# A change to a kernel

A Trainium2 kernel in Tile. Each change is traced through the code before it is run; then its result is given, and at the end why.

## The inputs

The reference program's inputs, by name, type and shape:

~~~text
L0_attn_x: float32 [16, 256, 128]
L0_attn_Wq: float32 [128, 128]
L0_attn_Wk: float32 [128, 128]
L0_attn_Wv: float32 [128, 128]
L0_attn_Wbeta: float32 [64, 128]
L0_attn_bbeta: float32 [64]
L0_attn_Wmix: float32 [64, 128]
L0_attn_bmix: float32 [64]
L0_attn_Wout: float32 [128, 128]
L0_attn_bout: float32 [128]
L0_attn_ln_g: float32 [128]
L0_attn_ln_b: float32 [128]
L0_ffn_Wr: float32 [8, 128]
L0_ffn_W1: float32 [8, 128, 512]
L0_ffn_b1: float32 [8, 512]
L0_ffn_W2: float32 [8, 512, 128]
L0_ffn_b2: float32 [8, 128]
L0_ffn_fw1: float32 [128, 512]
L0_ffn_fb1: float32 [512]
L0_ffn_fw2: float32 [512, 128]
L0_ffn_fb2: float32 [128]
L1_attn_decay: float32 [16]
L1_attn_Wq: float32 [128, 128]
L1_attn_Wv: float32 [128, 128]
L1_attn_Wg: float32 [128, 128]
L1_attn_Wo: float32 [128, 128]
L1_attn_ln_gamma: float32 [128]
L1_attn_ln_beta: float32 [128]
L1_ffn_wqkv: float32 [2, 128, 1536]
L1_ffn_q_scale: float32 [2, 64]
L1_ffn_k_scale: float32 [2, 64]
L1_ffn_wo: float32 [2, 512, 128]
L1_ffn_ln_g: float32 [2, 128]
L1_ffn_ln_b: float32 [2, 128]
L1_ffn_w1: float32 [2, 128, 682]
L1_ffn_b1: float32 [2, 682]
L1_ffn_w2: float32 [2, 341, 128]
L1_ffn_b2: float32 [2, 128]
~~~

## The kernel

This version passes the check below. Parts that the changes do not touch are left out, as marked.

~~~python
from contextlib import ExitStack
import numpy as np
import concourse.bass as bass
import concourse.tile as tile
from concourse import mybir
from concourse._compat import with_exitstack
F32 = mybir.dt.float32
BF16 = mybir.dt.bfloat16
U32 = mybir.dt.uint32
I32 = mybir.dt.int32
AF = mybir.ActivationFunctionType
ALU = mybir.AluOpType
AX = mybir.AxisListType
PSUM = bass.MemoryType.PSUM
P = 128
BATCH = 16
SEQ = 256
D = 128
TOK = BATCH * SEQ
NT = TOK // P
BW = 512
NB = TOK // BW
LN_EPS = 1e-5
NH0, HD0 = 32, 4
BMIN, BMAX = 0.85, 0.9995
DEN_EPS = 1e-6
NE = 8
INTER = 512
NIC = INTER // P
CAP = max(int(1.25 * (TOK * 2 / NE)), 4)
SLOTS = NE * CAP
NOWHERE = 2 * SLOTS
NH1, HD1 = 16, 8
DEPTH = 2
HEADS, DH = 8, 64
WIN = 64
INNER = HEADS * DH
HID = int(D * 4 * 2 / 3)
QK_SCALE = 8.0
NEG = -1e30
FCH = [(0, 128), (128, 128), (256, HID - 256)]
# ... lines 42 to 49 stand in the diff
    return at, n
def _tables():
    f4 = np.float32
    at, n = _layout()
    c = np.zeros((P, n), f4)
    def put(name, a):
        lo, width = at[name]
        c[: a.shape[0], lo : lo + width] = a
    put("ident", np.eye(P, dtype=f4))
    p = np.arange(P)
    same = (p[:, None] // HD0) == (p[None, :] // HD0)
    put("sel", np.concatenate([(same & (p[None, :] % HD0 == cc)) for cc in range(HD0)], 1).astype(f4))
    put("blk", same.astype(f4))
    put("behind", -(p[:, None] > p[None, :]).astype(f4))
    put("rep4", (np.arange(NH0)[:, None] == p[None, :] // HD0).astype(f4))
    put("rep8", (np.arange(NH1)[:, None] == p[None, :] // HD1).astype(f4))
    half = HD0 // 2
    inv = (f4(1.0) / f4(10000.0) ** (np.arange(half, dtype=f4) / f4(half))).astype(f4)
    ang = (np.arange(SEQ, dtype=f4)[:, None] * inv[None, :]).astype(f4)
    cos, sin = np.cos(ang).astype(f4), np.sin(ang).astype(f4)
# ... lines 70 to 72 left out
    hi = np.arange(0, DH, 2, dtype=f4)
# ... lines 74 to 79 left out
    scale = (base[None, :] ** power[:, None]).astype(f4)
    scale = np.concatenate([scale, scale], 1)
    cos, sin = np.cos(fr).astype(f4), np.sin(fr).astype(f4)
    sin = np.concatenate([-sin[:, : DH // 2], sin[:, DH // 2 :]], 1)
    tab = np.stack([cos * scale * f4(QK_SCALE), sin * scale * f4(QK_SCALE), cos / scale, sin / scale])
    put("xpos", tab.reshape(4, 2, P, DH).transpose(2, 0, 1, 3).reshape(P, -1).astype(f4))
    put("desc", np.tile(np.arange(NE, 0, -1, dtype=f4), (P, 1)))
# ... lines 87 to 94 left out
    a = np.concatenate([np.eye(P)] + 4 * [m0] + 4 * [m1], 1)
    return a.astype(ml_dtypes.bfloat16)
@with_exitstack
def tile_kernel(ctx: ExitStack, tc: tile.TileContext, i: dict, out: bass.AP, last: int = 4):
    nc = tc.nc
    pe, dve, act, pool = nc.tensor, nc.vector, nc.scalar, nc.gpsimd
    def mm(o, lhsT, rhs, start=True, stop=True):
        pe.matmul(o, lhsT, rhs, start=start, stop=stop)
    const = ctx.enter_context(tc.tile_pool(name="const", bufs=1))
# ... lines 104 to 122 stand in the diff
    nat["L0_attn_Wbeta"] = load_square("L0_attn_Wbeta", 2 * NH0)
    nat["L0_attn_Wmix"] = load_square("L0_attn_Wmix", 2 * NH0)
# ... lines 125 to 138 stand in the diff
    nc.sync.dma_start(out=fw1, in_=i["L0_ffn_fw1"])
    fw2 = mw.tile([P, NIC, D], F32, name="fw2")
    nc.sync.dma_start(out=fw2, in_=i["L0_ffn_fw2"].rearrange("(c p) d -> p c d", p=P))
    w1 = mw.tile([P, NE, INTER], F32, name="w1")
    w2 = mw.tile([P, NE, NIC, D], F32, name="w2")
    for e in range(NE):
        nc.sync.dma_start(out=w1[:, e, :], in_=i["L0_ffn_W1"][e])
        nc.sync.dma_start(out=w2[:, e, :, :], in_=i["L0_ffn_W2"][e].rearrange("(c p) d -> p c d", p=P))
    brow = mw.tile([(NE + 1) * NIC, P], F32, name="brow")
    act.dma_start(out=brow[0 : NE * NIC, :], in_=i["L0_ffn_b1"].rearrange("e (c p) -> (e c) p", p=P))
    act.dma_start(out=brow[NE * NIC :, :], in_=i["L0_ffn_fb1"].rearrange("(c p) -> c p", p=P))
    b2row = mw.tile([NE + 1, D], F32, name="b2row")
    act.dma_start(out=b2row[0:NE, :], in_=i["L0_ffn_b2"])
# ... lines 152 to 161 stand in the diff
    for l in range(DEPTH):
        r = 2 + 8 * l
        act.dma_start(out=vrow[r : r + 1, :], in_=i["L1_ffn_ln_g"][l : l + 1, :])
        act.dma_start(out=vrow[r + 1 : r + 2, :], in_=i["L1_ffn_ln_b"][l : l + 1, :])
        for part in range(2):
            for ci, (lo, w) in enumerate(FCH):
                q = r + 2 + 3 * part + ci
                act.dma_start(
                    out=vrow[q : q + 1, 0:w],
                    in_=i["L1_ffn_b1"][l : l + 1, part * HID + lo : part * HID + lo + w],
                )
    eps = const.tile([P, 1], F32, name="eps")
    pool.memset(eps, LN_EPS)
    deneps = const.tile([P, 1], F32, name="deneps")
    pool.memset(deneps, DEN_EPS)
    halfc = const.tile([P, 1], F32, name="halfc")
    pool.memset(halfc, 0.5)
    ones = const.tile([P, P], F32, name="ones")
    pool.memset(ones, 1.0)
    xs = tc.dram_tile([SLOTS, D], F32, name="xs")
    ys = tc.dram_tile([SLOTS, D], F32, name="ys")
    zeros = mw.tile([P, 8 * D], F32, name="zeros")
    pool.memset(zeros, 0.0)
    for lo in range(0, SLOTS, 8 * P):
# ... lines 186 to 188 left out
    def stats(mv, n, *parts):
        st = small.tile([P, len(parts), 6], F32, tag="bnst", name="bnst", bufs=4)
        for q, a in enumerate(parts):
            dve.bn_stats(st[:, q, :], a)
        dve.bn_aggr(mv[:, n, :], st.rearrange("p a b -> p (a b)"))
    def rstd(mv, n=NT):
        r = small.tile([P, n], F32, tag="rstd", name="rstd")
        act.activation(r, mv[:, :, 1], AF.Sqrt, bias=eps)
        dve.reciprocal(r, r)
        return r
    def normalize(eng, o, a, mv, r, n):
        eng.tensor_scalar(o, a, mv[:, n, 0:1], r[:, n : n + 1], ALU.subtract, ALU.mult)
    def transposed(ps, name, n=P):
        t = ps.tile([P, BW], F32, tag="tr", name="wtr")
        pe.transpose(t[:, :n], nat[name], ident[:n, :n])
        return t[:, :n]
    with ExitStack() as c:
        ap = c.enter_context(tc.tile_pool(name="a_big", bufs=1))
        wk = c.enter_context(tc.tile_pool(name="a_wk", bufs=2))
        pp = c.enter_context(tc.tile_pool(name="a_pp", bufs=3, space=PSUM))
        nd = c.enter_context(tc.tile_pool(name="a_nd", bufs=3, space=PSUM))
        tr = c.enter_context(tc.tile_pool(name="a_tr", bufs=2, space=PSUM))
        wt = {}
        def new_w(name):
            wt[name] = ap.tile([P, P], F32, name="w_" + name)
            return wt[name]
        for name, key in (("L0_attn_Wq", "q"), ("L0_attn_Wk", "k")):
# ... lines 216 to 245 left out
        t = tr.tile([P, BW], F32, tag="tr", name="btr")
# ... lines 247 to 249 left out
        mv = ap.tile([P, NT, 2], F32, name="mv")
# ... lines 251 to 257 left out
        sel = con("sel").rearrange("p (c q) -> p c q", c=HD0)
        def wtile(tag, bufs=2):
            return wk.tile([P, BW], F32, tag=tag, name=tag, bufs=bufs)
        mv2 = ap.tile([P, NT, 2], F32, name="mv2")
        def front(b):
            pt = tr.tile([P, BW], F32, tag="tr", name="ht")
# ... lines 264 to 267 left out
            hT = wtile("hT")
            act.copy(hT, pt)
            def proj(w):
                o = pp.tile([P, BW], F32, tag="pp", name="pp")
                mm(o, wt[w], hT)
                return o
            def feature(key):
                ps, pr = proj(key), proj(key + "r")
# ... lines 276 to 302 left out
        def back(b, beta, pk, pq, kv, th):
            ys = []
            for m in range(2):
# ... lines 306 to 322 left out
                ys.append(rd)
            pool.tensor_tensor(ys[0], ys[0], ys[1], ALU.add)
            po = tr.tile([P, BW], F32, tag="tr", name="po")
            for j in range(4):
                n = 4 * b + j
                js = slice(j * P, (j + 1) * P)
                mm(po[:, js], ys[0][:, js], wt["o"], stop=False)
                mm(po[:, js], ones[0:1, :], bout, start=False)
                dve.tensor_tensor(h[:, n, :], h[:, n, :], po[:, js], ALU.add)
                stats(mv2, n, h[:, n, :])
        made = front(0)
        for b in range(NB):
            ahead = front(b + 1) if b + 1 < NB else None
            back(b, *made)
            made = ahead
        r = rstd(mv2)
        for n in range(NT):
            normalize(dve, h[:, n, :], h[:, n, :], mv2, r, n)
# ... lines 341 to 353 stand in the diff
    wo = dw.tile([P, DEPTH, INNER // P, D], F32, name="wo")
    fa = dw.tile([P, DEPTH, 2 * HID], F32, name="fa")
    nc.sync.dma_start(out=fa, in_=i["L1_ffn_w1"].rearrange("l p o -> p l o"))
    fb = dw.tile([P, DEPTH, 3, D], F32, name="fb")
    for l in range(DEPTH):
        nc.sync.dma_start(out=wo[:, l], in_=i["L1_ffn_wo"][l].rearrange("(c p) d -> p c d", p=P))
        for ci, (lo, w) in enumerate(FCH):
            nc.sync.dma_start(out=fb[:w, l, ci, :], in_=i["L1_ffn_w2"][l, lo : lo + w, :])
    fb2 = dw.tile([P, DEPTH, D], F32, name="fb2")
    for l in range(DEPTH):
        act.dma_start(out=fb2[:, l, :], in_=i["L1_ffn_b2"][l].partition_broadcast(P))
    qks = dw.tile([P, DEPTH, 2, DH], F32, name="qks")
    for l in range(DEPTH):
        act.dma_start(out=qks[:, l, 0, :], in_=i["L1_ffn_q_scale"][l].partition_broadcast(P))
        act.dma_start(out=qks[:, l, 1, :], in_=i["L1_ffn_k_scale"][l].partition_broadcast(P))
    maskb = dw.tile([P, P + 8 * P], BF16, name="maskb")
    act.dma_start(out=maskb, in_=i["masks"])
    with ExitStack() as c:
        ap = c.enter_context(tc.tile_pool(name="b_big", bufs=1))
        wk = c.enter_context(tc.tile_pool(name="b_wk", bufs=2))
        tr = c.enter_context(tc.tile_pool(name="b_tr", bufs=2, space=PSUM))
        ph = c.enter_context(tc.tile_pool(name="b_ph", bufs=4, space=PSUM))
        py = c.enter_context(tc.tile_pool(name="b_py", bufs=2, space=PSUM))
        wr = ap.tile([P, NE], F32, name="wr")
        act.copy(wr, transposed(tr, "L0_ffn_Wr", NE))
        nb1 = (NE + 1) * NIC
        t = tr.tile([P, BW], F32, tag="tr", name="b1t")
# ... lines 381 to 386 stand in the diff
        r = rstd(mv)
        hT = ap.tile([P, NT, P], F32, name="hT")
        hn = ap.tile([P, NT, D], F32, name="hn")
        lg = ap.tile([P, NT, NE], F32, name="lg")
        for b in range(NB):
            pt = tr.tile([P, BW], F32, tag="tr", name="ht")
            for j in range(4):
                n = 4 * b + j
                normalize(dve, hn[:, n, :], x[:, n, :], mv, r, n)
                pe.transpose(pt[:, j * P : (j + 1) * P], hn[:, n, :], ident)
            act.copy(hT[:, 4 * b : 4 * b + 4, :].rearrange("p n t -> p (n t)"), pt)
            pl = tr.tile([P, BW], F32, tag="tr", name="pl")
            for j in range(4):
                mm(pl[:, j * NE : (j + 1) * NE], hT[:, 4 * b + j, :], wr)
            dve.tensor_copy(lg[:, 4 * b : 4 * b + 4, :].rearrange("p n e -> p (n e)"), pl[:, : 4 * NE])
        def ffn(src, width, wa, bias0, wb, use):
            hid = wk.tile([P, NIC, BW], F32, tag="hid", name="hid")
# ... lines 404 to 409 left out
            t = py.tile([P, BW], F32, tag="py", name="py")
# ... lines 411 to 415 left out
        def rt(tag, shape=S3, dtype=F32):
            return ap.tile(shape, dtype, name="r_" + tag)
        def bc(a):
            return a.unsqueeze(2).to_broadcast(S3)
        desc = con("desc").unsqueeze(1).to_broadcast(S3)
# ... lines 421 to 447 left out
        for e in range(NE):
            el = wk.tile([P, NT], F32, tag="el", name="el")
            dve.tensor_tensor(el, match[:, :, e], ok, ALU.mult)
            pos = tr.tile([P, BW], F32, tag="tr", name="pos")
            mm(pos[:, 0:NT], con("behind"), el)
            mm(pos[:, NT : 2 * NT], ones, el)
            run = wk.tile([P, NT], F32, tag="run", name="run")
            dve.tensor_tensor_scan(run, ones[:, 0:NT], pos[:, NT : 2 * NT], 0.0, ALU.mult, ALU.add)
            dve.tensor_tensor(run, run, pos[:, 0:NT], ALU.add)
            over = wk.tile([P, NT], F32, tag="over", name="over")
# ... lines 458 to 460 left out
            dve.scalar_tensor_tensor(
                place[:, :, e], run, float(e * CAP - 1 - NOWHERE), el, ALU.add, ALU.mult
            )
        into, outof = [], []
        for k in range(2):
            dve.tensor_tensor(t8, oh[k], place, ALU.mult)
            mi = rt(f"sl{k}", [P, NT])
            dve.tensor_reduce(mi, t8, AX.X, ALU.add)
# ... lines 469 to 475 stand in the diff
        for n in range(NT):
            for k in range(2):
                sent.append(pool.indirect_dma_start(
                    out=xs, out_offset=bass.IndirectOffsetOnAxis(ap=into[k][:, n : n + 1], axis=0),
                    in_=hn[:, n, :], in_offset=None, bounds_check=SLOTS - 1, oob_is_err=False,
                ))
        for k, s in enumerate(sent):
            tc.declare_no_dep(s.ins, group="sent", reason="rows of slots that differ")
# ... lines 484 to 490 stand in the diff
        dve.tensor_tensor(sh[1], e2, sh[0], ALU.mult)
        w9 = rt("w9", [P, NT, NE + 1])
        dve.tensor_tensor(oh[0], oh[0], bc(sh[0]), ALU.mult)
        dve.tensor_tensor(oh[1], oh[1], bc(sh[1]), ALU.mult)
        dve.tensor_tensor(w9[:, :, 0:NE], oh[0], oh[1], ALU.add)
        dve.tensor_scalar(w9[:, :, NE], ok, -1.0, 1.0, ALU.mult, ALU.add)
        for b in range(NB):
            tw = tr.tile([P, BW], F32, tag="tr", name="wT")
            for j in range(4):
                pe.transpose(tw[: NE + 1, j * P : (j + 1) * P], w9[:, 4 * b + j, :], ident)
            wT = wk.tile([NE + 1, BW], F32, tag="wT", name="wT")
            act.copy(wT, tw[: NE + 1, :])
            t2 = tr.tile([P, BW], F32, tag="tr", name="bw")
            for j in range(4):
                mm(t2[:, j * P : (j + 1) * P], wT[:, j * P : (j + 1) * P], b2row)
            xb = x[:, 4 * b : 4 * b + 4, :].rearrange("p n d -> p (n d)")
            dve.tensor_tensor(xb, xb, t2, ALU.add)
# ... lines 508 to 513 left out
            ffn(hT[:, 4 * b : 4 * b + 4, :].rearrange("p n t -> p (n t)"), BW, fw1, NE * NIC, fw2, add_fallback)
        for e in range(NE):
            for lo in range(0, CAP, BW):
                width = min(BW, CAP - lo)
                rows = slice(e * CAP + lo, e * CAP + lo + width)
                xe = wk.tile([P, 4, D], F32, tag="xe", name="xe", bufs=4)
                ld = nc.sync.dma_start(
                    out=xe[:, 0 : width // P, :], in_=xs[rows, :].rearrange("(j p) d -> p j d", p=P)
                )
                pt = tr.tile([P, BW], F32, tag="tr", name="et")
                for j in range(width // P):
                    pe.transpose(pt[:, j * P : (j + 1) * P], xe[:, j, :], ident)
                xT = wk.tile([P, BW], F32, tag="xT", name="xT", bufs=3)
                dve.tensor_copy(xT[:, :width], pt[:, :width])
                def keep(t, rows=rows, width=width):
                    ye = wk.tile([P, BW], F32, tag="ye", name="ye", bufs=3)
                    dve.tensor_copy(ye[:, :width], t)
                    nc.sync.dma_start(
                        out=ys[rows, :].rearrange("(j p) d -> p j d", p=P),
# ... lines 533 to 623 stand in the diff
        pm = c.enter_context(tc.tile_pool(name="d_pm", bufs=4, space=PSUM))
        pq = c.enter_context(tc.tile_pool(name="d_pq", bufs=2, space=PSUM))
        pS = c.enter_context(tc.tile_pool(name="d_ps", bufs=2, space=PSUM))
        def bank():
            return pm.tile([P, BW], F32, tag="pm", name="pm")
        def bank2():
            return pq.tile([P, BW], F32, tag="pq", name="pq")
        def powered(o, a, lo, first):
            dve.tensor_scalar(o, a, lo, None, first)
            pool.tensor_tensor(o, o, mhalf.to_broadcast(list(o.shape)), ALU.pow)
        mhalf = ap.tile([P, 1], F32, name="mhalf")
        pool.memset(mhalf, -0.5)
# ... lines 636 to 681 stand in the diff
            def __init__(self, l, n):
                self.l, self.n, self.a = l, n, n % 2
            def project(self):
# ... lines 685 to 691 stand in the diff
                for k in (1, 0):
                    ps = bank2()
                    mm(ps, hTs[l, b][:, j * P : (j + 1) * P], wqkv[:, l, k * INNER : (k + 1) * INNER])
                    sq = wk.tile([P, INNER], F32, tag="sq", name="sq")
                    act.activation(sq, ps, AF.Square)
                    t2 = wk.tile([P, INNER], F32, tag="t2", name="t2", bufs=3)
                    act.copy(t2, ps)
                    wide = lambda a: a.unsqueeze(1).to_broadcast([P, HEADS, DH])
                    dve.tensor_tensor(heads(rot[:, k, :]), heads(ps), wide(tabs[l][:, 2 * k, a, :]), ALU.mult)
                    dve.tensor_reduce(ss[:, j, k, :], heads(sq), AX.X, ALU.add)
                    pool.tensor_tensor(heads(t2), heads(t2), wide(tabs[l][:, 2 * k + 1, a, :]), ALU.mult)
                    halves = lambda a: a.rearrange("p (h z d) -> p h z d", z=2, d=H2)
                    pool.tensor_tensor(halves(rot[:, k, :]), halves(rot[:, k, :]), halves(t2)[:, :, ::-1, :], ALU.add)
            def root(self):
# ... lines 706 to 709 left out
                y = wk.tile([P, n], F32, tag="rn", name="rn")
                t = wk.tile([P, n], F32, tag="nt", name="nt", bufs=1)
# ... lines 712 to 720 left out
            def values(self):
                l, n, a = self.l, self.n, self.a
                ps = bank()
# ... lines 724 to 737 left out
            def turn(self):
# ... lines 739 to 743 left out
                for k in (1, 0):
                    ps = bank()
# ... lines 746 to 749 left out
            def scores(self):
# ... lines 751 to 753 left out
                for q in range(2):
                    S.append(pS.tile([P, 4, P], F32, tag="S", name="S"))
                    mm(S[q].rearrange("p h t -> p (h t)"), identb, mk, stop=False)
                for hp in range(HEADS // 2):
                    for w in range(2):
                        for q in range(2):
                            rows = slice(q * DH, (q + 1) * DH)
                            lo = a * P + w * DH - DH
# ... lines 762 to 777 left out
            def flip(self):
                self.pT = []
                for q in range(2):
                    ps = bank()
# ... lines 782 to 786 left out
            def finish(self):
# ... lines 788 to 790 left out
                for q in range(2):
                    for hp in range(4):
                        for w in range(2):
                            ws = slice(w * DH, (w + 1) * DH)
                            mm(av[q][ws, hp, :], self.pT[q][:, hp, ws], vs_[l, n][w][:, 2 * hp + q, :])
                rc = wk.tile([P, 2, 4, 1], F32, tag="rc", name="rc", bufs=3)
                for q in range(2):
                    dve.reciprocal(rc[:, q], av[q][:, :, DH : DH + 1])
                    dve.tensor_tensor(o[:, :, q, :], av[q][:, :, 0:DH], rc[:, q].to_broadcast([P, 4, DH]), ALU.mult)
            def back(self):
                ps = bank()
                for ci in range(INNER // P):
                    pe.transpose(ps[:, ci * P : (ci + 1) * P], self.o[:, ci].rearrange("p q d -> p (q d)"), ident)
                self.oT = wk.tile([P, INNER], F32, tag="oT", name="oT")
                act.copy(self.oT, ps)
            def outward(self):
                l, n = self.l, self.n
                ps = bank()
                for ci in range(INNER // P):
                    mm(ps[:, :D], self.oT[:, ci * P : (ci + 1) * P], wo[:, l, ci, :], start=ci == 0, stop=ci == INNER // P - 1)
                dve.tensor_tensor(u[:, n, :], u[:, n, :], ps[:, :D], ALU.add)
                if n % 2:
                    q = n // 2
# ... lines 814 to 819 stand in the diff
                self.ns = range(4 * b, 4 * b + 4)
            def measure(self, part):
                for n in self.ns[2 * part : 2 * part + 2]:
                    stats(mv, n, u[:, n, 0:DH], up[:, n, :])
                if part:
                    powered(rs[:, 4 * self.b : 4 * self.b + 4], mv[:, 4 * self.b : 4 * self.b + 4, 1], LN_EPS, ALU.add)
            def rows(self):
                bs = slice(self.ns[0], self.ns[0] + 4)
                dve.scalar_tensor_tensor(nm[:, bs], mv[:, bs, 0], -1.0, rs[:, bs], ALU.mult, ALU.mult)
                self.hn = []
                for n in self.ns:
                    hn = wk.tile([P, D], F32, tag="hn", name="hn", bufs=4)
                    for o, a in ((hn[:, 0:DH], u[:, n, 0:DH]), (hn[:, DH:D], up[:, n, :])):
                        act.activation(o, a, AF.Identity, bias=nm[:, n : n + 1], scale=rs[:, n : n + 1])
                    self.hn.append(hn)
            def columns(self):
                vc = self.vc
                pt = bank()
                for j in range(4):
                    pe.transpose(pt[:, j * P : (j + 1) * P], self.hn[j], ident)
                self.hT = wk.tile([P, BW], F32, tag="hT2", name="hT2", bufs=1)
                act.activation(self.hT, pt, AF.Identity, bias=cols[:, vc + 1 : vc + 2], scale=cols[:, vc : vc + 1])
                ub = u[:, self.ns[0] : self.ns[0] + 4, :]
                pool.tensor_tensor(ub, ub, fb2[:, self.l, :].unsqueeze(1).to_broadcast([P, 4, D]), ALU.add)
# ... lines 844 to 851 left out
            def hidden(self):
                self.hid = wk.tile([P, 3, BW], F32, tag="hid", name="hid", bufs=1)
                for ci, (lo, w) in enumerate(FCH):
                    pa = bank2() if ci < 2 else bank()
                    mm(pa[:w], fa[:, self.l, lo : lo + w], self.hT)
                    dve.scalar_tensor_tensor(
                        self.hid[:w, ci, :], pa[:w], cols[:w, self.vc + 2 + ci : self.vc + 3 + ci], self.ge[ci][:w],
                        ALU.add, ALU.mult,
                    )
            def close(self):
                l, b = self.l, self.b
                po = bank()
                for j in range(4):
                    js = slice(j * P, (j + 1) * P)
                    for ci, (lo, w) in enumerate(FCH):
                        mm(po[:, js], self.hid[:w, ci, js], fb[:w, l, ci, :], start=ci == 0, stop=ci == 2)
                ub = u[:, 4 * b : 4 * b + 4, :].rearrange("p n d -> p (n d)")
                dve.tensor_tensor(ub, ub, po, ALU.add)
                if l == DEPTH - 1:
                    xb = x[:, 4 * b : 4 * b + 4, :].rearrange("p n d -> p (n d)")
                    pool.tensor_tensor(xb, xb, ub, ALU.add)
                    nc.sync.dma_start(
                        out=out.rearrange("b (a p) d -> p (b a) d", p=P)[:, 4 * b : 4 * b + 4, :],
                        in_=x[:, 4 * b : 4 * b + 4, :],
                    )
# ... lines 877 to 895 stand in the diff
                do("raised", 0)
# ... lines 897 to 902 stand in the diff
                feed("gates", 9)
                feed("hidden", 10)
# ... lines 905 to 910 stand in the diff
    "L0_attn_bmix", "L0_attn_Wout", "L0_attn_bout", "L0_attn_ln_g", "L0_attn_ln_b", "L0_ffn_Wr", "L0_ffn_W1",
    "L0_ffn_b1", "L0_ffn_W2", "L0_ffn_b2", "L0_ffn_fw1", "L0_ffn_fb1", "L0_ffn_fw2", "L0_ffn_fb2",
    "L1_attn_decay", "L1_attn_Wq", "L1_attn_Wv", "L1_attn_Wg", "L1_attn_Wo", "L1_attn_ln_gamma",
    "L1_attn_ln_beta", "L1_ffn_wqkv", "L1_ffn_q_scale", "L1_ffn_k_scale", "L1_ffn_wo", "L1_ffn_ln_g",
    "L1_ffn_ln_b", "L1_ffn_w1", "L1_ffn_b1", "L1_ffn_w2", "L1_ffn_b2",
]
def _build(inputs, last=4):
    import concourse.bacc as bacc
    nc = bacc.Bacc("TRN2", target_bir_lowering=False, num_devices=1)
    arrays, args = {}, {}
    given = {n: np.ascontiguousarray(inputs[n]) for n in _INS} | {"consts": _tables(), "masks": _masks()}
    for name, a in given.items():
        arrays[f"in_{name}_dram"] = a
        args[name] = nc.dram_tensor(f"in_{name}_dram", a.shape, mybir.dt.from_np(a.dtype), kind="ExternalInput").ap()
    out = nc.dram_tensor("out_0_dram", (BATCH, SEQ, D), F32, kind="ExternalOutput").ap()
    with tile.TileContext(nc) as tc:
        tile_kernel(tc, args, out, last)
# ... lines 928 to 933 left out
~~~

## The check

Each version is built for the chip and then run in the instruction-level simulator with its race detector on. The run must end, and the outputs must be finite and agree with the reference within bounds. A version can fail by a data race, a semaphore race, a deadlock, NaN or inf, wrong values, a read of memory that it has not written, or a refusal by the build. The simulator fills memory that was never written with NaN and refuses most reads of bytes that still belong to an earlier tile. Tile gives a tile its slot at its first write; tiles of one tag take their slots in the order in which the code first writes them, while other ready work may be reordered; a deadlock over slots is found when the kernel is built.

## Change 1, to the kernel above

~~~diff
--- before.py
+++ after.py
@@ -42,8 +42,8 @@
 def _layout():
     at, n = {}, 0
     for name, width in (
-        ("ident", P), ("sel", 4 * P), ("blk", P), ("behind", P), ("rep4", P), ("rep8", P),
-        ("cos", SEQ), ("sin", SEQ), ("xpos", 4 * 2 * DH), ("desc", NE),
+        ("ident", P), ("sel", 4 * P), ("blk", P), ("rep4", P), ("cos", SEQ), ("sin", SEQ),
+        ("behind", P), ("rep8", P), ("xpos", 4 * 2 * DH), ("desc", NE),
     ):
         at[name] = (n, width)
         n += width
@@ -104,19 +104,27 @@
     small = ctx.enter_context(tc.tile_pool(name="small", bufs=2))
     moe = ExitStack()
     mw = moe.enter_context(tc.tile_pool(name="b_w", bufs=1, side="right"))
+    first = ExitStack()
+    aw = first.enter_context(tc.tile_pool(name="a_w", bufs=1))
     at, ncf = _layout()
-    cf = const.tile([P, ncf], F32, name="cf")
+    na, nb = at["sel"][0], at["behind"][0]
+    cf = [
+        (0, const.tile([P, na], F32, name="cf")),
+        (na, aw.tile([P, nb - na], F32, name="cfa")),
+        (nb, mw.tile([P, ncf - nb], F32, name="cfb")),
+    ]
     x = const.tile([P, NT, D], F32, name="x")
     xin = i["L0_attn_x"].rearrange("b (a p) d -> p (b a) d", p=P)
     nc.sync.dma_start(out=x[:, 0:4, :], in_=xin[:, 0:4, :])
-    act.dma_start(out=cf[:, 0 : at["cos"][0]], in_=i["consts"][:, 0 : at["cos"][0]])
-    act.dma_start(out=cf[:, at["cos"][0] :], in_=i["consts"][:, at["cos"][0] :])
+    for lo, t in cf:
+        act.dma_start(out=t, in_=i["consts"][:, lo : lo + t.shape[1]])
     def con(name, rows=P):
         lo, width = at[name]
-        return cf[:rows, lo : lo + width]
+        at0, t = [g for g in cf if g[0] <= lo][-1]
+        return t[:rows, lo - at0 : lo - at0 + width]
     ident = con("ident")
     def load_square(name, rows=P):
-        t = const.tile([rows, D], F32, name="n_" + name)
+        t = (aw if name.startswith("L0_attn") else mw).tile([rows, D], F32, name="n_" + name)
         nc.sync.dma_start(out=t, in_=i[name])
         return t
     nat = {n: load_square(n) for n in ("L0_attn_Wq", "L0_attn_Wk", "L0_attn_Wv")}
@@ -125,14 +133,14 @@
     nat["L0_attn_Wout"] = load_square("L0_attn_Wout")
     for g in range(1, NB):
         nc.sync.dma_start(out=x[:, 4 * g : 4 * g + 4, :], in_=xin[:, 4 * g : 4 * g + 4, :])
-    bm = const.tile([NH0, 2, 2], F32, name="bm")
+    bm = aw.tile([NH0, 2, 2], F32, name="bm")
     act.dma_start(out=bm[:, 0, :], in_=i["L0_attn_bbeta"].rearrange("(h m) -> h m", m=2))
     act.dma_start(out=bm[:, 1, :], in_=i["L0_attn_bmix"].rearrange("(h m) -> h m", m=2))
-    bout = const.tile([1, D], F32, name="bout")
+    bout = aw.tile([1, D], F32, name="bout")
     act.dma_start(out=bout, in_=i["L0_attn_bout"].unsqueeze(0))
-    g0 = const.tile([P, D], F32, name="g0")
+    g0 = aw.tile([P, D], F32, name="g0")
     act.dma_start(out=g0, in_=i["L0_attn_ln_g"].partition_broadcast(P))
-    b0 = const.tile([P, D], F32, name="b0")
+    b0 = aw.tile([P, D], F32, name="b0")
     act.dma_start(out=b0, in_=i["L0_attn_ln_b"].partition_broadcast(P))
     nat["L0_ffn_Wr"] = load_square("L0_ffn_Wr", NE)
     fw1 = mw.tile([P, INTER], F32, name="fw1")
@@ -152,10 +160,10 @@
     act.dma_start(out=b2row[NE : NE + 1, :], in_=i["L0_ffn_fb2"].unsqueeze(0))
     for n in ("L1_attn_Wq", "L1_attn_Wv", "L1_attn_Wg", "L1_attn_Wo"):
         nat[n] = load_square(n)
-    dec = const.tile([NH1, 1], F32, name="dec")
+    dec = mw.tile([NH1, 1], F32, name="dec")
     act.dma_start(out=dec, in_=i["L1_attn_decay"].unsqueeze(1))
     NV = 2 + 8 * DEPTH
-    vrow = const.tile([NV, P], F32, name="vrow")
+    vrow = mw.tile([NV, P], F32, name="vrow")
     pool.memset(vrow, 0.0)
     act.dma_start(out=vrow[0:1, :], in_=i["L1_attn_ln_gamma"].unsqueeze(0))
     act.dma_start(out=vrow[1:2, :], in_=i["L1_attn_ln_beta"].unsqueeze(0))
@@ -341,13 +349,7 @@
             pool.tensor_tensor(h[:, n, :], h[:, n, :], g0, ALU.mult)
             pool.tensor_tensor(x[:, n, :], x[:, n, :], b0, ALU.add)
             dve.tensor_tensor(x[:, n, :], x[:, n, :], h[:, n, :], ALU.add)
-    def store():
-        o = out.rearrange("b (a p) d -> p (b a) d", p=P)
-        for g in range(NB):
-            nc.sync.dma_start(out=o[:, 4 * g : 4 * g + 4, :], in_=x[:, 4 * g : 4 * g + 4, :])
-    if last == 1:
-        moe.close()
-        return store()
+    first.close()
     dw = ctx.enter_context(tc.tile_pool(name="d_w", bufs=1))
     wqkv = dw.tile([P, DEPTH, 3 * INNER], F32, name="wqkv")
     nc.sync.dma_start(out=wqkv, in_=i["L1_ffn_wqkv"].rearrange("l p o -> p l o"))
@@ -381,6 +383,41 @@
         pe.transpose(t[:, :nb1], brow, ident[:nb1, :nb1])
         b1c = ap.tile([P, nb1], F32, name="b1c")
         act.copy(b1c, t[:, :nb1])
+        cols = dw.tile([P, NV], F32, name="cols")
+        t = tr.tile([P, BW], F32, tag="tr", name="vt")
+        pe.transpose(t[:, :NV], vrow, ident[:NV, :NV])
+        act.copy(cols, t[:, :NV])
+        cw = {}
+        for key in ("q", "v", "g", "o"):
+            cw[key] = dw.tile([P, P], F32, name="c_" + key)
+            act.activation(
+                cw[key], transposed(tr, "L1_attn_W" + key), AF.Identity, scale=0.5 if key == "o" else 1.0
+            )
+        t = tr.tile([P, BW], F32, tag="tr", name="dt")
+        mm(t[:, 0:1], con("rep8", NH1), dec)
+        lamc = dw.tile([P, 1], F32, name="lamc")
+        dve.tensor_copy(lamc, t[:, 0:1])
+        lam = dw.tile([P, 2, SEQ], F32, name="lam")
+        for q in range(2):
+            for z in range(2):
+                dve.tensor_scalar(lam[:, q, z * P : (z + 1) * P], ones, lamc, None, ALU.mult)
+        pool.memset(lam[:, :, 0:1], 0.0)
+        lamf = lam.rearrange("p s t -> p (s t)")
+        H2 = DH // 2
+        xpos = con("xpos").rearrange("p (k a d) -> p k a d", k=4, a=2)
+        tabs = []
+        for l in range(DEPTH):
+            tb = dw.tile([P, 4, 2, DH], F32, name=f"tabs{l}")
+            tabs.append(tb)
+            for k in range(2):
+                sc = qks[:, l, k, :]
+                dve.tensor_tensor(tb[:, 2 * k], xpos[:, 2 * k], sc.unsqueeze(1).to_broadcast([P, 2, DH]), ALU.mult)
+                for z in range(2):
+                    lo, hi = z * H2, (1 - z) * H2
+                    dve.tensor_tensor(
+                        tb[:, 2 * k + 1, :, hi : hi + H2], xpos[:, 2 * k + 1, :, lo : lo + H2],
+                        sc[:, hi : hi + H2].unsqueeze(1).to_broadcast([P, 2, H2]), ALU.mult,
+                    )
         mv = ap.tile([P, NT, 2], F32, name="mv")
         for n in range(NT):
             stats(mv, n, x[:, n, :])
@@ -469,7 +506,7 @@
             idx = rt(f"into{k}", [P, NT], U32)
             dve.tensor_scalar(idx, mi, float(NOWHERE), None, ALU.add)
             into.append(idx)
-            idx = rt(f"outof{k}", [P, NT], U32)
+            idx = dw.tile([P, NT], U32, name=f"outof{k}")
             dve.tensor_scalar(idx, mi, float(NOWHERE), float(SLOTS - 1), ALU.add, ALU.min)
             outof.append(idx)
         sent = []
@@ -484,7 +521,7 @@
             tc.add_to_no_dep_group("sent", s.ins)
         e2 = rt("e2", [P, NT])
         act.activation(e2, m1, AF.Exp)
-        sh = [rt("s1", [P, NT]), rt("s2", [P, NT])]
+        sh = [dw.tile([P, NT], F32, name=f"share{k}") for k in range(2)]
         dve.tensor_scalar(sh[0], e2, 1.0, None, ALU.add)
         dve.reciprocal(sh[0], sh[0])
         dve.tensor_tensor(sh[0], sh[0], ok, ALU.mult)
@@ -533,91 +570,7 @@
                         in_=ye[:, :width].rearrange("p (j d) -> p j d", d=D),
                     )
                 ffn(xT[:, :width], width, w1[:, e, :], e * NIC, w2[:, e, :, :], keep)
-        for n in range(NT):
-            for k in range(2):
-                g = wk.tile([P, D], F32, tag="g", name="g", bufs=8)
-                pool.indirect_dma_start(
-                    out=g, out_offset=None,
-                    in_=ys, in_offset=bass.IndirectOffsetOnAxis(ap=outof[k][:, n : n + 1], axis=0),
-                    bounds_check=SLOTS - 1, oob_is_err=False,
-                )
-                dve.scalar_tensor_tensor(
-                    x[:, n, :], g, sh[k][:, n : n + 1], x[:, n, :], ALU.mult, ALU.add
-                )
     moe.close()
-    if last == 2:
-        return store()
-    cols = dw.tile([P, NV], F32, name="cols")
-    with ExitStack() as c:
-        ap = c.enter_context(tc.tile_pool(name="c_big", bufs=1))
-        wk = c.enter_context(tc.tile_pool(name="c_wk", bufs=2))
-        tr = c.enter_context(tc.tile_pool(name="c_tr", bufs=4, space=PSUM))
-        pp = c.enter_context(tc.tile_pool(name="c_pp", bufs=4, space=PSUM))
-        t = tr.tile([P, BW], F32, tag="tr", name="vt")
-        pe.transpose(t[:, :NV], vrow, ident[:NV, :NV])
-        act.copy(cols, t[:, :NV])
-        wt = {}
-        for key in ("q", "v", "g", "o"):
-            wt[key] = ap.tile([P, P], F32, name="w_" + key)
-            act.copy(wt[key], transposed(tr, "L1_attn_W" + key))
-        t = tr.tile([P, BW], F32, tag="tr", name="dt")
-        mm(t[:, 0:1], con("rep8", NH1), dec)
-        lamc = ap.tile([P, 1], F32, name="lamc")
-        dve.tensor_copy(lamc, t[:, 0:1])
-        lam = ap.tile([P, 2, SEQ], F32, name="lam")
-        for s in range(2):
-            dve.tensor_scalar(lam[:, s, 0:P], ones, lamc, None, ALU.mult)
-            dve.tensor_scalar(lam[:, s, P:SEQ], ones, lamc, None, ALU.mult)
-        pool.memset(lam[:, :, 0:1], 0.0)
-        lamf = lam.rearrange("p s t -> p (s t)")
-        mv = ap.tile([P, NT, 2], F32, name="mv")
-        for n in range(NT):
-            stats(mv, n, x[:, n, :])
-        r = rstd(mv)
-        y = ap.tile([P, NT, D], F32, name="y")
-        gT = ap.tile([P, NB, BW], F32, name="gT")
-        mv2 = ap.tile([P, NT, 2], F32, name="mv2")
-        for b in range(NB):
-            pt = tr.tile([P, BW], F32, tag="tr", name="ht")
-            for j in range(4):
-                n = 4 * b + j
-                hn = wk.tile([P, D], F32, tag="hn", name="hn", bufs=4)
-                normalize(dve, hn, x[:, n, :], mv, r, n)
-                pe.transpose(pt[:, j * P : (j + 1) * P], hn, ident)
-            hT = wk.tile([P, BW], F32, tag="hT", name="hT")
-            act.copy(hT, pt)
-            ps = {}
-            for key in ("v", "q", "g"):
-                ps[key] = pp.tile([P, BW], F32, tag="pp", name="pp")
-                mm(ps[key], wt[key], hT)
-            act.activation(gT[:, b, :], ps["g"], AF.Silu)
-            st = wk.tile([P, BW], F32, tag="st", name="st")
-            dve.tensor_tensor_scan(st, lamf, ps["v"], 0.0, ALU.mult, ALU.add)
-            dve.tensor_tensor(st, st, ps["q"], ALU.mult)
-            pt = tr.tile([P, BW], F32, tag="tr", name="yt")
-            for j in range(4):
-                pe.transpose(pt[:, j * P : (j + 1) * P], st[:, j * P : (j + 1) * P], ident)
-            act.copy(y[:, 4 * b : 4 * b + 4, :].rearrange("p n d -> p (n d)"), pt)
-            for j in range(4):
-                stats(mv2, 4 * b + j, y[:, 4 * b + j, :])
-        r = rstd(mv2)
-        for b in range(NB):
-            pt = tr.tile([P, BW], F32, tag="tr", name="nt")
-            for j in range(4):
-                n = 4 * b + j
-                normalize(pool, y[:, n, :], y[:, n, :], mv2, r, n)
-                pe.transpose(pt[:, j * P : (j + 1) * P], y[:, n, :], ident)
-            yT = wk.tile([P, BW], F32, tag="yT", name="yT")
-            act.activation(yT, pt, AF.Identity, bias=cols[:, 1:2], scale=cols[:, 0:1])
-            pool.tensor_tensor(yT, yT, gT[:, b, :], ALU.mult)
-            po = pp.tile([P, BW], F32, tag="pp", name="po")
-            for j in range(4):
-                js = slice(j * P, (j + 1) * P)
-                mm(po[:, js], yT[:, js], wt["o"])
-            xb = x[:, 4 * b : 4 * b + 4, :].rearrange("p n d -> p (n d)")
-            dve.tensor_tensor(xb, xb, po, ALU.add)
-    if last == 3:
-        return store()
     with ExitStack() as c:
         ap = c.enter_context(tc.tile_pool(name="d_big", bufs=1))
         wk = c.enter_context(tc.tile_pool(name="d_wk", bufs=2))
@@ -636,46 +589,13 @@
         u = ap.tile([P, NT, D], F32, name="u")
         mv = ap.tile([P, NT, 2], F32, name="mv")
         rs = ap.tile([P, NT], F32, name="rs")
-        for b in range(NB):
-            ts = range(4 * b, 4 * b + 4)
-            for n in ts:
-                stats(mv, n, x[:, n, :])
-            powered(rs[:, 4 * b : 4 * b + 4], mv[:, 4 * b : 4 * b + 4, 1], LN_EPS, ALU.add)
-            for n in ts:
-                normalize(dve if n % 2 else pool, u[:, n, :], x[:, n, :], mv, rs, n)
         up = ap.tile([P, NT, DH], F32, name="up")
         upv = up.rearrange("p (b a) d -> p b a d", a=2)
         uv = u.rearrange("p (b a) d -> p b a d", a=2)
         pool.memset(upv[0:1, :, 0, :], 0.0)
         identb = maskb[:, 0:P]
-        xpos = con("xpos").rearrange("p (k a d) -> p k a d", k=4, a=2)
-        H2 = DH // 2
         heads = lambda a: a.rearrange("p (h d) -> p h d", d=DH)
-        tabs = []
-        for l in range(DEPTH):
-            tb = ap.tile([P, 4, 2, DH], F32, name=f"tabs{l}")
-            tabs.append(tb)
-            for k in range(2):
-                sc = qks[:, l, k, :]
-                dve.tensor_tensor(tb[:, 2 * k], xpos[:, 2 * k], sc.unsqueeze(1).to_broadcast([P, 2, DH]), ALU.mult)
-                for z in range(2):
-                    lo, hi = z * H2, (1 - z) * H2
-                    dve.tensor_tensor(
-                        tb[:, 2 * k + 1, :, hi : hi + H2], xpos[:, 2 * k + 1, :, lo : lo + H2],
-                        sc[:, hi : hi + H2].unsqueeze(1).to_broadcast([P, 2, H2]), ALU.mult,
-                    )
         hTs, kTs, vs_, sums, norms = {}, {}, {}, {}, {}
-        def columns(b):
-            pt = bank()
-            for j in range(4):
-                pe.transpose(pt[:, j * P : (j + 1) * P], u[:, 4 * b + j, :], ident)
-            hT = wk.tile([P, BW], F32, tag="hT", name="hT")
-            act.copy(hT[0:DH, :], pt[0:DH, :])
-            hs = hT[DH:P, :].rearrange("p (s t) -> p s t", t=SEQ)
-            ps = pt[DH:P, :].rearrange("p (s t) -> p s t", t=SEQ)
-            pool.memset(hs[:, :, 0:1], 0.0)
-            act.copy(hs[:, :, 1:SEQ], ps[:, :, 0 : SEQ - 1])
-            return hT
         magic = ap.tile([P, 1], F32, name="magic")
         pool.memset(magic, float(0x5F3759DF))
         class Tile:
@@ -685,7 +605,6 @@
                 l, n, a = self.l, self.n, self.a
                 b, j = n // 4, n % 4
                 if j == 0:
-                    hTs[l, b] = columns(b)
                     sums[l, b] = wk.tile([P, 4 * 2 * HEADS], F32, tag="ss", name="ss")
                 self.rot = rot = wk.tile([P, 2, INNER], F32, tag="rot", name="rot", bufs=6)
                 ss = sums[l, b].rearrange("p (j k h) -> p j k h", j=4, k=2)
@@ -814,6 +733,103 @@
                     nc.sync.dma_start(out=upv[1:113, q], in_=uv[0:112, q, :, DH:D])
                     nc.sync.dma_start(out=upv[113:128, q], in_=uv[112:127, q, :, DH:D])
                     nc.sync.dma_start(out=upv[0:1, q, 1, :], in_=uv[127:128, q, 0, DH:D])
+        def columns(l, b):
+            pt = bank()
+            for j in range(4):
+                pe.transpose(pt[:, j * P : (j + 1) * P], u[:, 4 * b + j, :], ident)
+            hTs[l, b] = hT = wk.tile([P, BW], F32, tag="hT", name="hT")
+            act.copy(hT[0:DH, :], pt[0:DH, :])
+            hs = hT[DH:P, :].rearrange("p (s t) -> p s t", t=SEQ)
+            ps = pt[DH:P, :].rearrange("p (s t) -> p s t", t=SEQ)
+            pool.memset(hs[:, :, 0:1], 0.0)
+            act.copy(hs[:, :, 1:SEQ], ps[:, :, 0 : SEQ - 1])
+        class Row:
+            def __init__(self, n):
+                self.n = n
+            def fetch(self):
+                self.g = []
+                for k in range(2):
+                    g = wk.tile([P, D], F32, tag="g", name="g", bufs=4)
+                    pool.indirect_dma_start(
+                        out=g, out_offset=None,
+                        in_=ys, in_offset=bass.IndirectOffsetOnAxis(ap=outof[k][:, self.n : self.n + 1], axis=0),
+                        bounds_check=SLOTS - 1, oob_is_err=False,
+                    )
+                    self.g.append(g)
+            def add(self):
+                for k in range(2):
+                    dve.scalar_tensor_tensor(
+                        x[:, self.n, :], self.g[k], sh[k][:, self.n : self.n + 1], x[:, self.n, :], ALU.mult, ALU.add
+                    )
+        class Decay:
+            def __init__(self, b):
+                self.b, self.ns = b, range(4 * b, 4 * b + 4)
+                self.bs = slice(4 * b, 4 * b + 4)
+            def spread(self, src):
+                self.mv = wk.tile([P, 4, 2], F32, tag="cmv", name="cmv", bufs=4)
+                self.rs = wk.tile([P, 4], F32, tag="crs", name="crs", bufs=4)
+                for j in range(4):
+                    stats(self.mv, j, src(j))
+                powered(self.rs, self.mv[:, :, 1], LN_EPS, ALU.add)
+            def rows(self, src, dst):
+                nm = wk.tile([P, 4], F32, tag="cnm", name="cnm", bufs=4)
+                dve.scalar_tensor_tensor(nm, self.mv[:, :, 0], -1.0, self.rs, ALU.mult, ALU.mult)
+                for j in range(4):
+                    act.activation(dst(j), src(j), AF.Identity, bias=nm[:, j : j + 1], scale=self.rs[:, j : j + 1])
+            def x_row(self, j):
+                return x[:, self.ns[j], :]
+            def y_row(self, j):
+                return self.y[:, j * P : (j + 1) * P]
+            def u_row(self, j):
+                return u[:, self.ns[j], :]
+            def measure_x(self):
+                self.spread(self.x_row)
+            def rows_x(self):
+                self.y = wk.tile([P, BW], F32, tag="cy", name="cy")
+                self.rows(self.x_row, self.y_row)
+            def turn_x(self):
+                pt = bank()
+                for j in range(4):
+                    pe.transpose(pt[:, j * P : (j + 1) * P], self.y_row(j), ident)
+                self.cT = wk.tile([P, BW], F32, tag="cT", name="cT", bufs=1)
+                act.copy(self.cT, pt)
+            def decay(self):
+                ps = {}
+                for key in ("v", "g", "q"):
+                    ps[key] = bank()
+                    mm(ps[key], cw[key], self.cT)
+                st = self.st = wk.tile([P, BW], F32, tag="st", name="st")
+                dve.tensor_tensor_scan(st, lamf, ps["v"], 0.0, ALU.mult, ALU.add)
+                self.gate = wk.tile([P, BW], F32, tag="gate", name="gate", bufs=1)
+                act.activation(self.gate, ps["g"], AF.Tanh, scale=0.5)
+                dve.scalar_tensor_tensor(self.gate, self.gate, 1.0, ps["g"], ALU.add, ALU.mult)
+                dve.tensor_tensor(st, st, ps["q"], ALU.mult)
+            def turn_y(self):
+                pt = bank()
+                for j in range(4):
+                    pe.transpose(pt[:, j * P : (j + 1) * P], self.st[:, j * P : (j + 1) * P], ident)
+                self.y = wk.tile([P, BW], F32, tag="cy", name="cy")
+                act.copy(self.y, pt)
+            def measure_y(self):
+                self.spread(self.y_row)
+            def rows_y(self):
+                self.rows(self.y_row, self.y_row)
+            def gated(self):
+                pt = bank()
+                for j in range(4):
+                    pe.transpose(pt[:, j * P : (j + 1) * P], self.y_row(j), ident)
+                self.st = wk.tile([P, BW], F32, tag="st", name="st")
+                act.activation(self.st, pt, AF.Identity, bias=cols[:, 1:2], scale=cols[:, 0:1])
+                pool.tensor_tensor(self.st, self.st, self.gate, ALU.mult)
+            def project(self):
+                po = bank()
+                for j in range(4):
+                    js = slice(j * P, (j + 1) * P)
+                    mm(po[:, js], self.st[:, js], cw["o"])
+                xb = x[:, self.bs, :].rearrange("p n d -> p (n d)")
+                dve.tensor_tensor(xb, xb, po, ALU.add)
+            def rows_u(self):
+                self.rows(self.x_row, self.u_row)
         class Feed:
             def __init__(self, l, b):
                 self.l, self.b, self.vc = l, b, 2 + 8 * l
@@ -877,19 +893,31 @@
         nm = ap.tile([P, NT], F32, name="nm")
         tiles = [Tile(l, n) for l in range(DEPTH) for n in range(NT)]
         feeds = [Feed(l, b) for l in range(DEPTH) for b in range(NB)]
+        decays = [Decay(b) for b in range(NB)]
+        fetched = [Row(n) for n in range(NT)]
         N = len(tiles)
         with tc.manual_schedule():
-            for t in range(-6, N + 9):
-                def do(step, lag):
-                    if 0 <= t + lag < N:
-                        getattr(tiles[t + lag], step)()
-                def feed(step, lag, *part):
+            for t in range(-22, N + 9):
+                def do(step, lag, of=tiles):
+                    if 0 <= t + lag < len(of):
+                        getattr(of[t + lag], step)()
+                def by_block(of, step, lag, *part):
                     q, r = divmod(t - lag, 4)
-                    if r == 0 and 0 <= q < len(feeds):
-                        getattr(feeds[q], step)(*part)
+                    if r == 0 and 0 <= q < len(of):
+                        getattr(of[q], step)(*part)
+                def feed(*a):
+                    by_block(feeds, *a)
+                def dec(*a):
+                    by_block(decays, *a)
                 do("scores", 0)
                 do("back", -2)
                 feed("columns", 9)
+                dec("turn_x", -14)
+                dec("turn_y", -13)
+                dec("gated", -11)
+                q, r = divmod(t + 7, 4)
+                if r == 0 and 0 <= q < DEPTH * NB:
+                    columns(q // NB, q % NB)
                 do("lower", 0)
                 do("project", 6)
                 do("flip", -1)
@@ -897,6 +925,15 @@
                 do("outward", -2)
                 do("turn", 2)
                 do("values", 3)
+                do("add", 20, fetched)
+                dec("measure_x", -16)
+                dec("rows_x", -15)
+                dec("decay", -14)
+                dec("measure_y", -13)
+                dec("rows_y", -12)
+                dec("project", -10)
+                dec("measure_x", -9)
+                dec("rows_u", -8)
                 feed("measure", 4, 0)
                 feed("measure", 7, 1)
                 feed("rows", 8)
@@ -905,6 +942,7 @@
                 feed("close", 11)
                 do("root", 6)
                 do("unit", 3)
+                do("fetch", 22, fetched)
                 do("finish", -1)
 _INS = [
     "L0_attn_x", "L0_attn_Wq", "L0_attn_Wk", "L0_attn_Wv", "L0_attn_Wbeta", "L0_attn_bbeta", "L0_attn_Wmix",
~~~

### Trace

1. Hunks in order.
- `_layout`: reorders columns to ident 0, sel 128, blk 640, rep4 768, cos 896, sin 1152, behind 1408, rep8 1536, xpos 1664, desc 2176; total 2184.
- Constants: `cf` splits into `const` [0,128), `aw` [128,1408), `mw` [1408,2184). `load_square` goes to `aw` or `mw`.
- `bm`, `bout`, `g0`, `b0` move to `aw`; `dec`, `vrow` to `mw`.
- `store` and the early exit go; `first.close()` precedes `d_w`.
- `cols`, `cw`, `lamc`, `lam`, `tabs` are built in phase B into `dw`; `cw["o"]` is scaled by 0.5.
- `outof` and `sh` move to `dw`.
- The gather loop and phase C are removed.
- The `u` normalisation, `tabs` and `columns` leave the head of phase D; `project` no longer calls `columns`.
- New `columns(l, b)`, `Row`, `Decay`; tags g, cmv, crs, cnm, cy, cT, st, gate; PSUM tag pm.
- The schedule starts at t = -22 with new steps.

2. Does `con` pick the right piece? For "behind", lo = 1408 gives piece `nb` at offset 0; "cos" at 896 gives piece `na` at offset 768, ending inside 1280. `_tables` uses the same `_layout`. Closed by `[g for g in cf if g[0] <= lo][-1]`.

3. Is a constant read after its pool closes? `aw` holds sel, blk, rep4, cos, sin and the L0_attn tensors, whose printed uses lie in phase A. behind, desc, rep8, xpos, `vrow`, `dec` and the L1_attn squares are read in phase B, before `moe.close()`. Phase D reads `ident` and `x` from `const`, and `cols`, `cw`, `lamf`, `tabs`, `outof`, `sh` from `dw`. `H2` stays a local of `tile_kernel`. The name `dec` is rebound to a function only after `mm(t[:, 0:1], con("rep8", NH1), dec)` has been traced. On the left side `first` closes before `dw` opens; `mw` is on the right.

4. Is the gate still Silu? `gate = tanh(0.5 g)`, then `(gate + 1) * g`, which equals 2·silu(g). The 0.5 in `cw["o"]` cancels the factor, and `project` has no bias. The `scalar_tensor_tensor` takes one PSUM input, `ps["g"]`, which respects the limit in the Trainium skill, "PSUM — Partial Sum Buffer". The `pool` operands `st`, `gate`, `hs`, `lam`, `rs` are in SBUF.

5. Gather and add. `fetch` of row n runs at t = n-22, at the end of the trip; `add` at t = n-20. Tag g has 4 slots, two per row. Rows 0 and 1 take all four at t = -22, -21. At t = -20 `add` of row 0 is written before `fetch` of row 2, so its slots have their last reader earlier in order. The `ys` stores and reads are on a `tc.dram_tile`, as before. No cycle.

6. Decay timeline for block b, with T = 4b. `by_block` fires at t = lag + 4q.
- T-17: last `add` of the block (row 4b+3). T-16 `measure_x`; T-15 `rows_x` (cy).
- T-14: `turn_x` early, `decay` later in the trip. T-13: `turn_y`, then `measure_y`. T-12 `rows_y`; T-11 `gated`; T-10 `project`.
- T-9 `measure_x` on the updated `x`; T-8 `rows_u`; T-7 `columns(0, b)`; T-6 `Tile.project`.
Each read follows its writer, and `self.mv`, `self.rs` belong to each `Decay` object.

7. Slots of the 2-slot tags (`d_wk` has `bufs=2`). cy: `rows_x(b)` lives T-15 to T-14, `turn_y(b)` T-13 to T-11, `rows_x(b+1)` starts at T-11 after `gated(b)`. At most two live. st: `decay(b)` T-14 to T-13, `gated(b)` T-11 to T-10, `decay(b+1)` T-10. At T-10 `dec("decay", -14)` precedes `dec("project", -10)`, so both are live: two slots, enough.

8. One-slot tags. cT is written and read at T-14; the next write is T-10. gate is written at T-14 and last read by `gated(b)` at T-11; the next write is `decay(b+1)` at T-10. The release comes one trip before the reuse.

9. cmv and crs, 4 slots each. Allocations for b: T-16 (read T-15), T-13 (read T-12), T-9 (read T-8). At t = -9 the tiles are b=0's third and b=1's second (4-13); b=2's first arrives at -8. Three at most. cnm is read in its own step.

10. PSUM. pm 4 + pq 2 + pS 2 = 8 banks, unchanged. `decay` takes three pm tiles and reads all of them in the same step: v by the scan, g by ACT then DVE, q by DVE. `turn_x`, `turn_y`, `gated`, `project` and `columns` also empty their bank in-step. A cycle would need all four pm slots held across the `decay` point by other steps. The printed `back`, `outward`, `columns`, `hidden` and `close` read theirs in-step. The allocation of `av` in `finish` and the bodies of `turn`, `flip`, `values` are left out. ACT and DVE on `ps["g"]`: the DVE op reads `self.gate`, the Tanh's output, so it waits for the ACT read. The four `mm` into `po[:, js]` are each a whole group on separate columns.

11. Layer 1 `columns`. q = 8+b fires at t = 25+4b. `feed("close", 11)` of layer 0, block b, runs at 11+4b, so `u` is final. Tag hT has 2 slots; block q is written at 4q-7 and read by `project` at 4q-6 to 4q-3. Its readers in `values` are left out; at lag 3 they would end at 4q, while block q+2 writes at 4q+1. The old call sat at 4q-6, so the one-trip shift still clears 4q. The last q = 15 fires at t = 53, inside the range.

12. Removed blocks. Phase D's `mv` and `rs` are now written only by `Feed.measure`: parts 0 and 1 fill all four rows before `powered` and `rows`. `u` block b is written at T-8, before `columns` and before `outward` at n+2. The final `xb + ub` in `close` follows `project` on `x`.

13. ScalarE now mixes Tanh with Identity and Square. The Trainium skill, "ScalarE: Activation LUTs", states that the compiler places a table load before each activation needing one, so this costs time only.

14. Space per partition. Phase B: `dw` gains `lam` 2048, `tabs` 4096, `cw` 2048 and under 700 bytes of small tiles, about 9 KiB. `aw` frees about 5 KiB of tables, 3 KiB of squares and 1.5 KiB of rows, and tag g's 4 KiB leaves `b_wk`. Phase D gains g 2, cy 4, cT 2, st 4, gate 2 KiB, plus about 5 KiB net in `dw`; `const` loses about 16 KiB. Net growth is a few KiB. The total cannot be formed, since several phase D tiles are left out.

15. Weighing. No printed line gives a fault. Possible ones, in order: a build refusal for SBUF in phase D (step 14), then a slot deadlock on pm (step 10). The riskiest new access is the one-slot `gate` rewritten at T-10, closed by `dec("gated", -11)` reading it a trip earlier. The forecast is a pass.

Verdict before the run: it passes the check (chance of passing: 66 in 100).

### Result

The version passed the check. It also gave the right result on a Trainium2 chip.

## Why change 1 passed

A near version deadlocked:

~~~text
DeadlockException: Deadlock detected!
Tile cmv_4043 (needed by I-4047, InstBNStatsAggregate from kernel.py::201) is waiting for a slot of tag 'cmv' (without tag= or offset=, a tile's tag is its name) of pool 'd_wk' (bufs=2); all of that tag's slots are held by cmv_4001, cmv_4017.
If the tiles on a line above must be live at the same time, raise bufs= for their tag or give some of them another tag.
  line 969, in kernel: nc, arrays = _build(inputs)
  line 964, in _build: with tile.TileContext(nc) as tc:
~~~

From that version to this one:

~~~diff
--- before.py
+++ after.py
@@ -767,11 +767,11 @@
                 self.bs = slice(4 * b, 4 * b + 4)
             def spread(self, src):
-                self.mv = wk.tile([P, 4, 2], F32, tag="cmv", name="cmv")
-                self.rs = wk.tile([P, 4], F32, tag="crs", name="crs")
+                self.mv = wk.tile([P, 4, 2], F32, tag="cmv", name="cmv", bufs=4)
+                self.rs = wk.tile([P, 4], F32, tag="crs", name="crs", bufs=4)
                 for j in range(4):
                     stats(self.mv, j, src(j))
                 powered(self.rs, self.mv[:, :, 1], LN_EPS, ALU.add)
             def rows(self, src, dst):
-                nm = wk.tile([P, 4], F32, tag="cnm", name="cnm")
+                nm = wk.tile([P, 4], F32, tag="cnm", name="cnm", bufs=4)
                 dve.scalar_tensor_tensor(nm, self.mv[:, :, 0], -1.0, self.rs, ALU.mult, ALU.mult)
                 for j in range(4):
@@ -799,5 +799,5 @@
                     ps[key] = bank()
                     mm(ps[key], cw[key], self.cT)
-                st = self.st = wk.tile([P, BW], F32, tag="st", name="st", bufs=1)
+                st = self.st = wk.tile([P, BW], F32, tag="st", name="st")
                 dve.tensor_tensor_scan(st, lamf, ps["v"], 0.0, ALU.mult, ALU.add)
                 self.gate = wk.tile([P, BW], F32, tag="gate", name="gate", bufs=1)
@@ -819,5 +819,5 @@
                 for j in range(4):
                     pe.transpose(pt[:, j * P : (j + 1) * P], self.y_row(j), ident)
-                self.st = wk.tile([P, BW], F32, tag="st", name="st", bufs=1)
+                self.st = wk.tile([P, BW], F32, tag="st", name="st")
                 act.activation(self.st, pt, AF.Identity, bias=cols[:, 1:2], scale=cols[:, 0:1])
                 pool.tensor_tensor(self.st, self.st, self.gate, ALU.mult)
~~~

The easiest place to break was the slot count of tag `cmv` in the interleaved `Decay` steps. `spread` runs three times per block, and its tile is last read one trip later by `rows`.

At t = -8 three tiles must be live, the first two of them written at t = -9:
- `dec("measure_x", -16)` does not fire, but `dec("measure_y", -13)` writes block 1's tile, read at t = -8.
- `dec("measure_x", -9)` writes block 0's tile, also read at t = -8.
- At t = -8, `dec("measure_x", -16)` writes block 2's tile before `dec("rows_y", -12)` and `dec("rows_u", -8)` read those two.

The line `tag="cmv", name="cmv", bufs=4` covers all three.

The near version used the pool's `bufs=2`. Its message shows cmv_4043 waiting while cmv_4001 and cmv_4017 hold both slots; these are likely block 2's tile and the two earlier ones. Their readers stand later in the `manual_schedule` order, on the same VectorE queue as the waiting `bn_aggr` (the `dve.scalar_tensor_tensor` in `rows`), so no slot is freed. The rule comes from the message and the code: a tag needs as many slots as it has tiles that must be live at once, as here, where the older tiles' readers stand behind the new tile's write on the same queue. That build gave no program.

`crs` follows the same pattern. `st` got a second slot, and `decay` of block b+1 is written before `project` of block b. Whether one slot would deadlock is not shown: the message does not name `st`, and the older tile's last readers are matmuls on TensorE. Those faults alone are not run.

The trace in hindsight. Step 9 decided it: its "Three at most" for cmv and crs is right, reached at t = -8, against four slots. Step 7 closed the two live `st` tiles.

Steps 10, 11 and 14 rested on left-out lines: `av`, the hT readers in `values`, and the phase D space total. The passing check settles the pm deadlock and SBUF space doubts, and the chip run gave the right result.

To carry over. When a phase is folded into a `manual_schedule` loop with lags, count each tag's live tiles within a trip in code order. A tile written earlier in the trip than an older tile's last reader needs its own slot in `bufs` when that reader stands behind the write on the same engine queue.
